# A change to a kernel

A Trainium2 kernel in Tile for eight cores. Each change is traced through the code before it is run; then its result is given, and at the end why.

## The inputs

From the reference program:

~~~python
kernel_name = 'mk_conv_seq_d1_conv_nchw512_3e84c6'
def setup_float32(seed: int = 0):
    np.random.seed(seed)
    _w = jnp.asarray
    def _rec_inputs():
        import jax
        import jax.numpy as jnp
        _gk = jax.random.key(0)
        x = -0.0001732 + 1 * jax.random.normal(jax.random.fold_in(_gk, 1), (4, 512, 48, 48), jnp.float32)
        return x
    x = _rec_inputs()
    def _L0_conv_setup():
        import math
        import jax, jax.numpy as jnp
        import numpy as np
        EPS = 1e-05
        NUM_GROUPS = 32
        def _group_norm(x, scale, bias):
            b, c, h, w = x.shape
            xr = x.reshape(b, NUM_GROUPS, c // NUM_GROUPS, h, w)
            mean = xr.mean(axis=(2, 3, 4), keepdims=True)
            var = xr.var(axis=(2, 3, 4), keepdims=True)
            xn = ((xr - mean) * jax.lax.rsqrt(var + EPS)).reshape(b, c, h, w)
            return xn * scale[None, :, None, None] + bias[None, :, None, None]
        key = jax.random.key(0)
        ks = jax.random.split(key, 4)
        B, C, H, W = (4, 512, 48, 48)
        return {'x': jax.random.normal(ks[0], (B, C, H, W), dtype=jnp.float32), 'gn_scale': jnp.ones((C,), dtype=jnp.float32), 'gn_bias': jnp.zeros((C,), dtype=jnp.float32), 'qkv_w': jax.random.normal(ks[1], (3 * C, C), dtype=jnp.float32) * (1.0 / math.sqrt(C)), 'qkv_b': jnp.zeros((3 * C,), dtype=jnp.float32), 'proj_w': jax.random.normal(ks[2], (C, C), dtype=jnp.float32) * (1.0 / math.sqrt(C)), 'proj_b': jnp.zeros((C,), dtype=jnp.float32), 'num_heads': 8}
    _L0_conv_all = _L0_conv_setup()
    _L0_conv_in = {k: v for k, v in _L0_conv_all.items() if k in ('gn_scale', 'gn_bias', 'qkv_w', 'qkv_b', 'proj_w', 'proj_b', )}
    del _L0_conv_all
    return {
        "x": x,
        "L0_conv_gn_scale": _L0_conv_in["gn_scale"],
        "L0_conv_gn_bias": _L0_conv_in["gn_bias"],
        "L0_conv_qkv_w": _L0_conv_in["qkv_w"],
        "L0_conv_qkv_b": _L0_conv_in["qkv_b"],
        "L0_conv_proj_w": _L0_conv_in["proj_w"],
        "L0_conv_proj_b": _L0_conv_in["proj_b"],
    }
def setup_inputs():
    return {k: jnp.asarray(v).astype(jnp.bfloat16) for k, v in setup_float32(0).items()}
~~~

## The kernel

This version passes the check below.

~~~python
import numpy as np
from concourse import mybir
import concourse.bass as bass
from concourse.libnrt import PhysicalAddress, get_dma_mask_from_physical, logical_to_physical_core_id
from concourse.masks import make_identity
BF = mybir.dt.bfloat16
F16 = mybir.dt.float16
F32 = mybir.dt.float32
I32 = mybir.dt.int32
ACT = mybir.ActivationFunctionType
ALU = mybir.AluOpType
ET = mybir.EngineType
AX = mybir.AxisListType
T = 1152
NT = T // 128
CHUNKS = [(0, 256), (256, 256), (512, 256), (768, 256), (1024, 128)]
VW = 65
KV = T + NT * 2 * VW
SCALE = float(np.float16(1.0 / np.sqrt(np.sqrt(64.0)))) ** 2
GROUP = [list(range(8))]
def input_shard_spec():
    return {"x": (("core_a", "core_b"), None, "hbm", None)}
def _phys(arm, rank):
    lg = arm.logical - arm.logical % 8 + rank
    return logical_to_physical_core_id(lg, arm.node_id_4 & 1, trn_type="TRN2")
def _route(arm, rank, engines=16):
    me, to = arm.pa.phys, _phys(arm, rank)
    free = get_dma_mask_from_physical(me, to)
    mine = [e for e in range(16) if free >> e & 1][:engines]
    pa = PhysicalAddress.from_phys(to)
    return dict(pid=pa.pnc, routing_id=pa.rid, dma_engine_mask=sum(1 << e for e in mine)), len(mine)
def kernel(tc, ins, outs):
    nc = tc.nc
    x_in = ins["x"][0].rearrange("(ct p) h w -> p ct (h w)", p=128)
    gsc, gbi = ins["L0_conv_gn_scale"], ins["L0_conv_gn_bias"]
    qkv_w, qkv_b = ins["L0_conv_qkv_w"], ins["L0_conv_qkv_b"]
    proj_w, proj_b = ins["L0_conv_proj_w"], ins["L0_conv_proj_b"]
    out = outs[0]
    import contextlib
    with contextlib.ExitStack() as es:
        P = lambda name, bufs: es.enter_context(tc.sbuf_pool(name=name, bufs=bufs))
        cst = P("cst", 1)
        wpool = P("wnat", 3)
        ppool = P("pexp", 13)
        npool = P("norm", 2)
        spool = P("small", 1)
        apool = P("aT", 3)
        S_ps = es.enter_context(tc.psum_pool(name="S", bufs=2))
        F_ps = es.enter_context(tc.psum_pool(name="F", bufs=1))
        A_ps = es.enter_context(tc.psum_pool(name="A", bufs=1))
        x_sb = cst.tile([128, 4, T], BF, name="x_sb")
        xn = cst.tile([128, 4, T], BF, name="xn")
        wT = [cst.tile([128, 4, 384], BF, name=f"wT{h}") for h in range(4)]
        pT = cst.tile([128, 4, 512], BF, name="pT")
        q_sb = [cst.tile([128, T], F16, name=f"q{h}") for h in range(4)]
        kv_own = [cst.tile([128, KV], F16, name=f"kvo{h}") for h in range(4)]
        kv_par = [cst.tile([128, KV], F16, name=f"kvp{h}") for h in range(4)]
        SENDS = [(4, w) for _, w in CHUNKS[:4]] + [(2, CHUNKS[4][1])] * 2
        recv = [cst.tile([128, 7, n * w], BF, name=f"recv{g}") for g, (n, w) in enumerate(SENDS)]
        stat = cst.tile([128, 8], F32, name="stat")
        stat_par = cst.tile([128, 8], F32, name="stat_par")
        ident = cst.tile([128, 128], BF, name="ident")
        G = cst.tile([128, 128], F32, name="G")
        vecs = cst.tile([128, 32], F32, name="vecs")
        vb = cst.tile([128, 512], BF, name="vb")
        rows = cst.tile([20, 128], BF, name="rows")
        colf = cst.tile([128, 20], F32, name="colf")
        recs = cst.tile([128, 5, 4, 4], F32, name="recs")
        flags = [cst.tile([1, 1], I32, name=f"flag{i}") for i in range(2)]
        cc = es.enter_context(tc.collective(
            replica_groups=GROUP, sems=11,
            shared_outs=[stat_par[:]] + [t[:] for t in kv_par] + [t[:] for t in recv]))
        sems = cc.sems
        w_view = qkv_w.rearrange("(s h p) c -> p h s c", s=3, h=4, p=128)
        pw_view = proj_w.rearrange("(o p) c -> p o c", p=128)
        for ct in range(4):
            nc.sync.dma_start(out=x_sb[:, ct, :], in_=x_in[:, ct, :])
        wn = [None] * 4
        def load_w(h):
            wn[h] = wpool.tile([128, 3, 512], BF, name=f"wn{h}", tag="wn")
            if h > 1:
                nc.gpsimd.tensor_copy(wn[h][:, 0, 0:1], stat_par[:, 0:1])
            nc.sync.dma_start(out=wn[h][:], in_=w_view[:, h])
        load_w(0)
        nc.sync.dma_start(out=rows[0:4, :], in_=gsc.rearrange("(c p) -> c p", p=128))
        nc.sync.dma_start(out=rows[4:8, :], in_=gbi.rearrange("(c p) -> c p", p=128))
        nc.sync.dma_start(out=rows[8:16, :], in_=qkv_b[0:1024].rearrange("(c p) -> c p", p=128))
        nc.sync.dma_start(out=rows[16:20, :], in_=proj_b.rearrange("(c p) -> c p", p=128))
        nc.sync.dma_start(out=vb[:], in_=qkv_b[1024:1536].rearrange("(o c) -> o c", o=1).broadcast_to([128, 512]))
        load_w(1)
        pwn = wpool.tile([128, 4, 512], BF, name="pwn", tag="pwn", bufs=1)
        oneb = spool.tile([128, 1], BF, name="oneb")
        nc.vector.memset(oneb[:], 1.0)
        one = spool.tile([128, 1], F32, name="one")
        nc.vector.memset(one[:], 1.0)
        seen = spool.tile([128, 2, 1], F32, name="seen")
        warm = spool.tile([128, 1], F32, name="warm")
        nc.scalar.activation(out=warm[:], in_=one[:], func=ACT.Sqrt)
        make_identity(nc, ident[:])
        nc.gpsimd.memset(G[:], 1.0 / 32.0)
        Gv = G[:].rearrange("p (g c) -> p g c", c=16)
        nc.gpsimd.affine_select(out=Gv, in_=Gv, compare_op=ALU.is_ge, fill=0.0, base=0,
                                pattern=[[-16, 8], [0, 16]], channel_multiplier=1)
        nc.gpsimd.affine_select(out=Gv, in_=Gv, compare_op=ALU.is_ge, fill=0.0, base=15,
                                pattern=[[16, 8], [0, 16]], channel_multiplier=-1)
        for h in range(4):
            ones = kv_own[h][:, T:].rearrange("p (j d) -> p j d", d=VW)[:, :, 64:65]
            nc.gpsimd.memset(ones, 1.0)
        bn = spool.tile([128, 4, 3, 6], F32, name="bn")
        junk = spool.tile([128, T], BF, name="junk")
        acc = spool.tile([128, 2], F32, name="acc")
        sq = spool.tile([128, 4], F32, name="sq")
        st = stat[:].rearrange("p (c k) -> p c k", k=2)
        nc.scalar.activation(out=junk[:], in_=x_sb[:, 1, :], func=ACT.Identity, accum_out=acc[:, 0:1])
        nc.scalar.activation(out=junk[:], in_=x_sb[:, 1, :], func=ACT.Square, accum_out=acc[:, 1:2])
        for ct in (0, 2, 3):
            for c in range(3):
                nc.vector.bn_stats(out=bn[:, ct, c, :], in_=x_sb[:, ct, c * 384:(c + 1) * 384])
            nc.vector.bn_aggr(out=st[:, ct, :], in_=bn[:, ct])
            nc.vector.scalar_tensor_tensor(out=st[:, ct, 1:2], in0=st[:, ct, 0:1], scalar=st[:, ct, 0:1],
                                           in1=st[:, ct, 1:2], op0=ALU.mult, op1=ALU.add)
        nc.gpsimd.tensor_scalar(out=st[:, 1, :], in0=acc[:], scalar1=1.0 / T, scalar2=0.0, op0=ALU.mult, op1=ALU.add)
        def send_pair(dst, src, sem):
            for arm in tc.SwitchCoreId([ET.Pool], n=128):
                r, n = _route(arm, arm.logical % 8 ^ 1)
                assert n == 16
                cc.remote_dma(dst, src, remote_sem=sem, **r)
            cc.wait_inc(sem, 16, acquire=[dst])
        send_pair(stat_par[:], stat[:], sems[0])
        load_w(2)
        load_w(3)
        nc.gpsimd.tensor_copy(pwn[:, 0, 0:1], stat_par[:, 0:1])
        nc.sync.dma_start(out=pwn[:], in_=pw_view)
        def bank_pair(dt=F32, n=512):
            return [F_ps.tile([128, n], dt, name=f"F{b}", tag=f"F{b}")[:] for b in range(2)]
        def s_pair(dt=F32, n=512):
            t = S_ps.tile([128, 2, n], dt, name="S", tag="S")
            return [t[:, b, :] for b in range(2)]
        def normalize(ct, lo, n, eng):
            o, i_ = xn[:, ct, lo:lo + n], x_sb[:, ct, lo:lo + n]
            if eng is nc.scalar:
                nc.scalar.activation(out=o, in_=i_, func=ACT.Identity, scale=ga[:, ct:ct + 1], bias=gb[:, ct:ct + 1])
            else:
                eng.tensor_scalar(out=o, in0=i_, scalar1=ga[:, ct:ct + 1], scalar2=gb[:, ct:ct + 1],
                                  op0=ALU.mult, op1=ALU.add)
        with tc.manual_schedule(engines={ET.PE, ET.Activation}):
            TR = 66.0
            def w_fill(h, copies, pair=bank_pair):
                st = {}
                def tr(k):
                    if k == 0:
                        st["ps"] = pair(BF, 1024)
                    for ct in range(4):
                        o = k % 2 * 512 + ct * 128
                        nc.tensor.transpose(st["ps"][k // 2][:, o:o + 128], wn[h][:, k, ct * 128:(ct + 1) * 128], ident[:])
                    if k == 2:
                        for i, copy in enumerate(copies):
                            copy(wT[h][:, :, i * 128:(i + 1) * 128],
                                 st["ps"][i // 2][:, i % 2 * 512:i % 2 * 512 + 512].rearrange("p (c o) -> p c o", c=4))
                return [(4 * TR + 200, lambda k=k: tr(k)) for k in range(3)]
            def p_fill():
                st = {}
                def tr(ct):
                    if ct == 0:
                        st["ps"] = bank_pair(BF, 1024)
                    for o in range(4):
                        nc.tensor.transpose(st["ps"][ct // 2][:, (ct % 2 * 4 + o) * 128:(ct % 2 * 4 + o + 1) * 128],
                                            pwn[:, o, ct * 128:(ct + 1) * 128], ident[:])
                    if ct % 2:
                        nc.vector.tensor_copy(pT[:, ct - 1:ct + 1, :].rearrange("p c o -> p (c o)"), st["ps"][ct // 2])
                return [(4 * TR + 200, lambda ct=ct: tr(ct)) for ct in range(4)]
            def run(fill):
                for _, fn in fill:
                    fn()
            cps = s_pair(BF, 1024)[0]
            nc.tensor.transpose(cps[:, 0:20], rows[:], ident[0:20, 0:20])
            nc.scalar.copy(colf[:], cps[:, 0:20])
            gam, bet, bqk, pbf = colf[:, 0:4], colf[:, 4:8], colf[:, 8:16], colf[:, 16:20]
            late = []
            run(w_fill(0, [nc.scalar.copy] * 2 + [lambda *a: late.append(a)], s_pair))
            def warm_up(n):
                for _ in range(n):
                    nc.tensor.matmul(wps[0][:, 0:256], lhsT=ident[:], rhs=x_sb[:, 0, 0:256], start=True, stop=True)
            wps = bank_pair()
            warm_up(2)
            gps = A_ps.tile([128, 512], F32, name="av0")
            nc.tensor.matmul(gps[:, 0:8], lhsT=G[:], rhs=stat[:], start=True, stop=False)
            warm_up(1)
            nc.tensor.matmul(gps[:, 0:8], lhsT=G[:], rhs=stat_par[:], start=False, stop=True)
            warm_up(12)
            sm4 = lambda name: spool.tile([128, 4], F32, name=name)
            gm = gps[:, 0:8].rearrange("p (c k) -> p c k", k=2)
            msq, var, sd, rs, ga, mg, nb, gb = map(sm4, ["msq", "var", "sd", "rs", "ga", "mg", "nb", "gb"])
            nc.scalar.activation(out=msq[:], in_=gm[:, :, 0], func=ACT.Square)
            nc.vector.tensor_tensor(out=var[:], in0=gm[:, :, 1], in1=msq[:], op=ALU.subtract)
            nc.vector.tensor_scalar(out=var[:], in0=var[:], scalar1=0.0, scalar2=1e-5, op0=ALU.max, op1=ALU.add)
            nc.scalar.activation(out=sd[:], in_=var[:], func=ACT.Sqrt)
            nc.scalar.activation(out=warm[:], in_=sd[:, 0:1], func=ACT.Exp, scale=-1.0)
            nc.vector.tensor_tensor(out=mg[:], in0=gm[:, :, 0], in1=gam, op=ALU.mult)
            nc.vector.reciprocal(out=rs[:], in_=sd[:])
            nc.vector.tensor_tensor(out=ga[:], in0=rs[:], in1=gam, op=ALU.mult)
            nc.vector.tensor_tensor(out=nb[:], in0=rs[:], in1=mg[:], op=ALU.mult)
            nc.vector.tensor_tensor(out=gb[:], in0=bet, in1=nb[:], op=ALU.subtract)
            for ct in range(4):
                normalize(ct, 0, 256, nc.scalar if ct == 3 else nc.vector)
            for ct in range(4):
                normalize(ct, 512, 640, nc.gpsimd)
            for ct in range(2):
                normalize(ct, 256, 256, nc.vector)
            ROWS = [slice(0, 64), slice(64, 128)]
            paused = set()
            def order(ps):
                with tc.high_priority():
                    nc.vector.tensor_copy(seen[:, 0, :], ps[0][:, 0:1])
                    nc.vector.tensor_copy(seen[:, 1, :], ps[1][:, 0:1])
            def proj_fill(jobs, full=False, act="", pair=bank_pair):
                st = {}
                ops = []
                for flip in range(1 if full else 2):
                    for ct in range(4):
                        for i in range(max(map(len, jobs))):
                            ops.append((ct, flip, i))
                def mm(ct, flip, i):
                    for r in range(2):
                        b = r ^ flip
                        if i >= len(jobs[b]):
                            continue
                        rw, (kind, h, a, n) = slice(0, 128) if full else ROWS[r], jobs[b][i]
                        o = sum(j[3] for j in jobs[b][:i])
                        dst = st["ps"][b][:, o:o + n]
                        if kind == "v":
                            e0 = 256 + (a % 128)
                            lhsT, rhs = xn[rw, ct, a // 128 * 128:a // 128 * 128 + 128], wT[h][rw, ct, e0:e0 + n]
                        else:
                            s0 = 0 if kind == "q" else 128
                            lhsT, rhs = wT[h][rw, ct, s0:s0 + 128], xn[rw, ct, a:a + n]
                        nc.tensor.matmul(dst, lhsT=lhsT, rhs=rhs, start=(ct == 0 and flip == 0 and i == 0),
                                         stop=(ct == 3 and (full or flip == 1)), skip_group_check=True)
                def drain(eng):
                    for b in range(2):
                        o = i = 0
                        while i < len(jobs[b]):
                            kind, h, a, n = jobs[b][i]
                            if kind == "v":
                                m = 1
                                while n == 128 and i + m < len(jobs[b]) and jobs[b][i + m][0] == "v":
                                    m += 1
                                j0, e0, ne = a // 128, a % 128 // 64, n // 64
                                dst = kv_own[h][:, T:].rearrange("p (j e d) -> p j e d", e=2, d=VW)
                                bias = vb[:, h * 128 + a % 128:h * 128 + a % 128 + n]
                                bias = bias.rearrange("p (o e d) -> p o e d", o=1, d=64).broadcast_to([128, m, ne, 64])
                                nc.vector.tensor_tensor(
                                    out=dst[:, j0:j0 + m, e0:e0 + ne, 0:64],
                                    in0=st["ps"][b][:, o:o + m * n].rearrange("p (j e d) -> p j e d", j=m, d=64),
                                    in1=bias, op=ALU.add)
                            else:
                                m = 1
                                si = 0 if kind == "q" else 1
                                dst, src = (q_sb, kv_own)[si][h][:, a:a + n], st["ps"][b][:, o:o + n]
                                bias = bqk[:, si * 4 + h:si * 4 + h + 1]
                                if kind in eng:
                                    nc.scalar.activation(out=dst, in_=src, func=ACT.Identity, bias=bias)
                                else:
                                    nc.vector.tensor_scalar(out=dst, in0=src, scalar1=bias, scalar2=None, op0=ALU.add)
                            o += m * n
                            i += m
                def step(k):
                    if k == 0:
                        st["ps"] = pair()
                    mm(*ops[k])
                    if not full and 2 * (k + 1) == len(ops):
                        order(st["ps"])
                    if k + 1 == len(ops):
                        drain(act)
                def cost(op):
                    ns = [sum(e[3] for e in j) for j in jobs]
                    return 0.0 if op[2] else (sum(ns) if full else max(ns)) * 0.52
                fns = [(cost(ops[k]), lambda k=k: step(k)) for k in range(len(ops))]
                if not full:
                    paused.add(fns[len(ops) // 2 - 1][1])
                return fns
            q = lambda h, a, n: [("q", h, a, n)]
            k_ = lambda h, a, n: [("k", h, a, n)]
            v = lambda h, *js: [("v", h, j * 128, 128) for j in js]
            def send_kv(h):
                send_pair(kv_par[h][:], kv_own[h][:], sems[1 + h])
            units = [(0, c) for c in range(4)] + [(h, c) for h in range(1, 4) for c in range(3)]
            units += [(h, 3) for h in range(1, 4)] + [(h, 4) for h in range(4)]
            unit = {hc: u for u, hc in enumerate(units)}
            P_t, S_t, AV, aT, an_t = {}, {}, {}, {}, {}
            def steps_of(u):
                w = CHUNKS[units[u][1]][1]
                n = 512 // w
                return [(u, list(range(j, min(j + n, 18)))) for j in range(0, 18, n)]
            def kt(h, j):
                t = kv_own[h] if j < NT else kv_par[h]
                return t[:, j % NT * 128:(j % NT + 1) * 128]
            def vt(h, j):
                t = kv_own[h] if j < NT else kv_par[h]
                return t[:, T:].rearrange("p (j e d) -> p j e d", e=2, d=VW)[:, j % NT]
            def QK(st_):
                u, js = st_
                h, c = units[u]
                lo, w = CHUNKS[c]
                s_t = S_t[u, js[0]] = S_ps.tile([128, 2, 512], F32, name="S", tag="S")
                for i, j in enumerate(js):
                    k = kt(h, j)
                    for e, rw in enumerate(ROWS):
                        nc.tensor.matmul(s_t[:, e, i * w:(i + 1) * w], lhsT=k[rw], rhs=q_sb[h][rw, lo:lo + w],
                                         start=True, stop=True, skip_group_check=True)
            def EXP(st_):
                u, js = st_
                n = len(js) * CHUNKS[units[u][1]][1]
                p = P_t[u, js[0]] = ppool.tile([128, 2, 512], BF, name="P")
                nc.scalar.activation(out=p[:, :, 0:n], in_=S_t.pop((u, js[0]))[:, :, 0:n], func=ACT.Exp, scale=SCALE)
            def AVM(st_):
                u, js = st_
                h, c = units[u]
                w = CHUNKS[c][1]
                nt = w // 128
                if js[0] == 0:
                    AV[u] = [A_ps.tile([128, 512], F32, name=f"av{r}") for r in range(2)]
                p = P_t.pop((u, js[0]))
                for i, j in enumerate(js):
                    v = vt(h, j)
                    for e in range(2):
                        for t in range(nt):
                            n = e * nt + t
                            o = i * w + t * 128
                            for r, rw in enumerate(ROWS):
                                nc.tensor.matmul(AV[u][r][:, n * VW:(n + 1) * VW], lhsT=p[rw, e, o:o + 128],
                                                 rhs=v[rw, e, :], start=(j == 0 and n == 0), stop=(j == 17),
                                                 skip_group_check=True)
                if js[-1] == 17:
                    with tc.high_priority():
                        norm(u)
            def norm(u):
                nt = CHUNKS[units[u][1]][1] // 128
                n = 2 * nt
                a0, a1 = AV.pop(u)
                tmp = npool.tile([128, 4 * VW], F32, name="tmp")
                nc.vector.tensor_copy(tmp[:, 0:n * VW], a1[:, 0:n * VW])
                sm = npool.tile([128, 4, VW], F32, name="sm")
                nc.vector.tensor_tensor(out=sm[:, 0:n].rearrange("p n d -> p (n d)"), in0=a0[:, 0:n * VW],
                                        in1=tmp[:, 0:n * VW], op=ALU.add)
                h, c = units[u]
                rec = recs[:, c, h, :].rearrange("p (n o) -> p n o", o=1)
                nc.vector.reciprocal(out=rec[:, 0:n], in_=sm[:, 0:n, 64:65])
                an = an_t[u] = npool.tile([128, 2, 2, 64], BF, name="an", bufs=4)
                nc.vector.tensor_tensor(out=an[:, 0:nt].rearrange("p t e d -> p e t d"),
                                        in0=sm[:, 0:n, 0:64].rearrange("p (e t) d -> p e t d", e=2),
                                        in1=rec[:, 0:n].rearrange("p (e t) o -> p e t o", e=2).broadcast_to([128, 2, nt, 64]),
                                        op=ALU.mult)
            def a_fill(hcs, s=False):
                def go():
                    ps = s_pair(BF, 1024)[0] if s else F_ps.tile([128, 1024], BF, name="F0", tag="F0")[:]
                    o = 0
                    for h, c in hcs:
                        w = CHUNKS[c][1]
                        if c not in aT:
                            aT[c] = apool.tile([128, 4, 256], BF, name=f"aT{c % 4}", bufs=1)
                        an = an_t.pop(unit[h, c])
                        for t in range(w // 128):
                            nc.tensor.transpose(ps[:, o + t * 128:o + (t + 1) * 128],
                                                an[:, t].rearrange("p e d -> p (e d)"), ident[:])
                        o += w
                    o = 0
                    for h, c in hcs:
                        w = CHUNKS[c][1]
                        nc.vector.tensor_copy(aT[c][:, h, 0:w], ps[:, o:o + w])
                        o += w
                return [(200 + TR * sum(CHUNKS[c][1] // 128 for _, c in hcs), go)]
            def flag_fill(i, cs):
                def go():
                    n = 2 * CHUNKS[cs[0]][1] // 128
                    r = recs[:, cs[0]:cs[-1] + 1, :, 0:n]
                    m = len(cs) * 4 * n
                    bad = npool.tile([128, 2, 64], BF, name="bad")
                    b = [bad[:, k, 0:m].rearrange("p (c h n) -> p c h n", c=len(cs), h=4) for k in range(2)]
                    nc.vector.tensor_scalar(out=b[0], in0=r, scalar1=1e18, scalar2=None, op0=ALU.is_gt)
                    nc.vector.scalar_tensor_tensor(out=b[1], in0=r, scalar=1e-30, in1=b[0], op0=ALU.is_lt, op1=ALU.add)
                    ps = F_ps.tile([128, 512], F32, name="F0", tag="F0")[:] if i < 1 else s_pair()[0]
                    nc.tensor.matmul(ps[0:1, 0:m], lhsT=oneb[:], rhs=bad[:, 1, 0:m], start=True, stop=True)
                    nc.vector.tensor_reduce(out=flags[i][:], in_=ps[0:1, 0:m], op=ALU.max, axis=AX.X)
                return [(300, go)]
            def slow_softmax(c):
                lo, w = CHUNKS[c]
                pieces = [(kv, a, min(512, T - a)) for kv in (kv_own, kv_par) for a in range(0, T, 512)]
                flat = [wn[i][:].rearrange("p s c -> p (s c)") for i in range(1, 4)]
                def row(transposed, j):
                    if j < 12:
                        return flat[2 * transposed][:, j * 128:j * 128 + 128]
                    j += 6 * transposed - 12
                    return flat[1][:, j * 128:j * 128 + 128]
                for h in range(4):
                    for t in range(w // 128):
                        q0 = lo + t * 128
                        an = npool.tile([128, 2, 64], BF, name="an_s")
                        for e, rw in enumerate(ROWS):
                            def scores(i):
                                kv, a, n = pieces[i]
                                ps = F_ps.tile([128, 512], F32, name=f"F{i % 2}", tag=f"F{i % 2}")
                                nc.tensor.matmul(ps[:, 0:n], lhsT=q_sb[h][rw, q0:q0 + 128], rhs=kv[h][rw, a:a + n],
                                                 start=True, stop=True)
                                return ps[:, 0:n]
                            top = npool.tile([128, 8], F32, name="top")
                            for i in range(6):
                                nc.vector.tensor_reduce(out=top[:, i:i + 1], in_=scores(i), op=ALU.max, axis=AX.X)
                            nc.vector.tensor_reduce(out=top[:, 6:7], in_=top[:, 0:6], op=ALU.max, axis=AX.X)
                            nc.vector.tensor_scalar(out=top[:, 7:8], in0=top[:, 6:7], scalar1=-SCALE, scalar2=None,
                                                    op0=ALU.mult)
                            for i in range(6):
                                sc = scores(i)
                                kv, a, n = pieces[i]
                                for j in range(n // 128):
                                    g = (i // 3) * NT + a // 128 + j
                                    nc.scalar.activation(out=row(0, g), in_=sc[:, j * 128:j * 128 + 128], func=ACT.Exp,
                                                         scale=SCALE, bias=top[:, 7:8])
                            for b in range(3):
                                ps = F_ps.tile([128, 1024], BF, name="F0", tag="F0")
                                for j in range(6):
                                    nc.tensor.transpose(ps[:, j * 128:j * 128 + 128], row(0, 6 * b + j), ident[:])
                                to = flat[2][:, b * 768:b * 768 + 768] if b < 2 else flat[1][:, 768:1536]
                                nc.vector.tensor_copy(to, ps[:, 0:768])
                            ps = F_ps.tile([128, 512], F32, name="F1", tag="F1")
                            for j in range(18):
                                nc.tensor.matmul(ps[:, 0:VW], lhsT=row(1, j), rhs=vt(h, j)[:, e, :],
                                                 start=j == 0, stop=j == 17)
                            nc.vector.reciprocal(out=top[:, 0:1], in_=ps[:, 64:65])
                            nc.vector.tensor_scalar(out=an[:, e, :], in0=ps[:, 0:64], scalar1=top[:, 0:1], scalar2=None,
                                                    op0=ALU.mult)
                        ps = F_ps.tile([128, 1024], BF, name="F0", tag="F0")
                        nc.tensor.transpose(ps[:, 0:128], an[:].rearrange("p e d -> p (e d)"), ident[:])
                        nc.vector.tensor_copy(aT[c][:, h, t * 128:t * 128 + 128], ps[:, 0:128])
            def y_of(c, lo_oc, n):
                lo, w = CHUNKS[c]
                o = 4 * lo + lo_oc * w
                return xn[:].rearrange("p c t -> p (c t)")[:, o:o + n * w]
            def slow_proj(c):
                lo, w = CHUNKS[c]
                for oc in range(4):
                    ps = F_ps.tile([128, 512], F32, name=f"F{oc % 2}", tag=f"F{oc % 2}")
                    for h in range(4):
                        nc.tensor.matmul(ps[:, 0:w], lhsT=pT[:, h, oc * 128:(oc + 1) * 128], rhs=aT[c][:, h, 0:w],
                                         start=h == 0, stop=h == 3)
                    nc.vector.scalar_tensor_tensor(out=y_of(c, oc, 1), in0=ps[:, 0:w], scalar=pbf[:, oc:oc + 1],
                                                   in1=x_sb[:, oc, lo:lo + w], op0=ALU.add, op1=ALU.add)
            bads = {}
            GUARDS = [ET.PE, ET.Activation, ET.DVE]
            def load_flag(i):
                bads[i] = nc.values_load(flags[i][:], engines=GUARDS,
                                         skip_runtime_bounds_check_because="only compared with zero")
            def guard(i, cs):
                with tc.If(bads[i] != 0, label=f"guard{i}"):
                    for c in cs:
                        slow_softmax(c)
                        slow_proj(c)
            def hint(i):
                tc.mark_branch_hint_location(f"guard{i}", bads[i], GUARDS)
            lst = {}
            def last_fill(hs):
                c = len(CHUNKS) - 1
                lo, w = CHUNKS[c]
                def go():
                    if 0 in hs:
                        lst["ps"] = bank_pair()
                        for oc in range(4):
                            nc.tensor.matmul(lst["ps"][oc % 2][:, oc // 2 * w:(oc // 2 + 1) * w], lhsT=ident[:],
                                             rhs=x_sb[:, oc, lo:lo + w], start=oc < 2, stop=False, skip_group_check=True)
                    for oc in range(4):
                        for h in hs:
                            nc.tensor.matmul(lst["ps"][oc % 2][:, oc // 2 * w:(oc // 2 + 1) * w],
                                             lhsT=pT[:, h, oc * 128:(oc + 1) * 128], rhs=aT[c][:, h, 0:w],
                                             start=False, stop=h == 3, skip_group_check=True)
                    if 3 in hs:
                        for oc in range(4):
                            o, i = y_of(c, oc, 1), lst["ps"][oc % 2][:, oc // 2 * w:(oc // 2 + 1) * w]
                            if oc % 2:
                                nc.scalar.activation(out=o, in_=i, func=ACT.Identity, bias=pbf[:, oc:oc + 1])
                            else:
                                nc.vector.tensor_scalar(out=o, in0=i, scalar1=pbf[:, oc:oc + 1], scalar2=None, op0=ALU.add)
                return [(200 + (4 * len(hs) + (4 if 0 in hs else 0)) * TR, go)]
            def o_fill(c, ocs, full=False):
                lo, w = CHUNKS[c]
                st = {}
                ops = [(h, flip, i) for flip in range(1 if full else 2) for h in range(4) for i in range(len(ocs) // 2)]
                def step(k):
                    h, flip, i = ops[k]
                    if k == 0:
                        st["ps"] = bank_pair()
                    for r in range(2):
                        b, rw = r ^ flip, slice(0, 128) if full else ROWS[r]
                        oc = ocs[2 * i + b]
                        nc.tensor.matmul(st["ps"][b][:, i * w:(i + 1) * w], lhsT=pT[rw, h, oc * 128:(oc + 1) * 128],
                                         rhs=aT[c][rw, h, 0:w], start=(h == 0 and flip == 0 and i == 0),
                                         stop=(h == 3 and (full or flip == 1)), skip_group_check=True)
                    if not full and 2 * (k + 1) == len(ops):
                        order(st["ps"])
                    if k + 1 == len(ops):
                        for i in range(len(ocs)):
                            nc.vector.scalar_tensor_tensor(
                                out=y_of(c, ocs[i], 1), in0=st["ps"][i % 2][:, i // 2 * w:(i // 2 + 1) * w],
                                scalar=pbf[:, ocs[i]:ocs[i] + 1], in1=x_sb[:, ocs[i], lo:lo + w],
                                op0=ALU.add, op1=ALU.add)
                fns = [(w * 0.52, lambda k=k: step(k)) for k in range(len(ops))]
                paused.add(fns[len(ops) // 2 - 1][1])
                return fns
            def gather(g):
                c, ocs = (g, range(4)) if g < 4 else (4, range(2 * g - 8, 2 * g - 6))
                lo, w = CHUNKS[c]
                sem = sems[5 + g]
                y = y_of(c, ocs[0], len(ocs))
                for arm in tc.SwitchCoreId([ET.Pool, ET.SP], n=512):
                    rank = arm.logical % 8
                    if rank == 0:
                        total = 0
                        for r in range(1, 8):
                            total += bin(get_dma_mask_from_physical(_phys(arm, r), arm.pa.phys)).count("1")
                        cc.wait_inc(sem, total, acquire=[recv[g][:]])
                        for r in range(8):
                            o = out[r // 2].rearrange("(oc p) h w -> p oc (h w)", p=128)
                            o = o[:, ocs[0]:ocs[-1] + 1, r % 2 * T + lo: r % 2 * T + lo + w]
                            src = (y if r == 0 else recv[g][:, r - 1, :]).rearrange("p (oc w) -> p oc w", w=w)
                            nc.sync.dma_start(out=o, in_=src)
                    else:
                        rt, n = _route(arm, 0)
                        cc.remote_dma(recv[g][:, rank - 1, :], y, remote_sem=sem, **rt)
            OWN = 3
            allsteps = [steps_of(u) for u in range(len(units))]
            seq = [allsteps[u][i] for i in range(4) for u in range(OWN)]
            for u in range(OWN):
                seq += allsteps[u][4:]
            for u in range(OWN, len(units)):
                seq += allsteps[u]
            avseq = [s_ for u in range(len(units)) for s_ in allsteps[u]]
            pos = {(s_[0], s_[1][0]): i for i, s_ in enumerate(seq)}
            n = len(seq)
            last = {u: max(i for i, s_ in enumerate(seq) if s_[0] == u) for u in range(len(units))}
            end = {units[u]: last[u] for u in last}
            queue = []
            def at(step, pieces):
                queue.append((step, pieces))
            call = lambda fn, *a: [(0, lambda: fn(*a))]
            def a_pair():
                return [A_ps.tile([128, 512], F32, name=f"av{b}")[:] for b in range(2)]
            at(0, proj_fill([k_(0, 512, 256), k_(0, 768, 256)], True, pair=a_pair))
            at(0, proj_fill([v(0, 0, 1, 2, 3), v(0, 4, 5, 6, 7)], True))
            at(0, proj_fill([k_(0, 1024, 128), v(0, 8)], True, pair=a_pair))
            at(0, call(send_kv, 0))
            at(0, proj_fill([q(0, 768, 256), []], True))
            at(end[0, 3] + 4, a_fill([(0, c) for c in range(4)]))
            for h in range(1, 3):
                at(end[h, 2] + 4, a_fill([(h, c) for c in range(3)]))
            for h in range(1, 4):
                at(0, w_fill(h, [nc.vector.tensor_copy] * 3))
                at(0, proj_fill([q(h, 0, 512), k_(h, 0, 512)]))
                at(0, proj_fill([v(h, 0, 1, 2, 3), v(h, 4, 5, 6, 7)]))
                at(0, proj_fill([k_(h, 512, 512), q(h, 512, 256) + k_(h, 1024, 128) + v(h, 8)]))
                at(0, call(send_kv, h))
            at(0, p_fill())
            at(0, proj_fill([q(0, 1024, 128) + q(1, 768, 384), q(2, 768, 384)]))
            at(0, proj_fill([q(3, 768, 256), q(3, 1024, 128)], True))
            for c in range(3):
                at(end[3, c] + 4, a_fill([(3, c)]))
                at(end[3, c] + 4, o_fill(c, [0, 1]))
                at(end[3, c] + 4, o_fill(c, [2, 3]))
            at(end[2, 3] + 4, a_fill([(1, 3), (2, 3)]))
            t = end[3, 3] + 3
            at(t, flag_fill(0, range(4)))
            at(t, a_fill([(3, 3)]))
            at(t, o_fill(3, [0, 1]))
            at(t + 2, call(load_flag, 0))
            at(t + 2, call(hint, 0))
            at(t, o_fill(3, [2, 3]))
            at(t + 7, call(guard, 0, range(4)))
            for c in range(4):
                at(t + 7, call(gather, c))
            at(end[1, 4] + 4, a_fill([(0, 4), (1, 4)]))
            at(end[2, 4] + 3, a_fill([(2, 4)]))
            at(end[2, 4] + 3, last_fill(range(3)))
            state = {"ops": [], "t": 0, "credit": 0.0}
            def pump(g, budget):
                state["credit"] = min(state["credit"], 350.0) + budget
                while True:
                    if not state["ops"]:
                        nxt = next((e for e in queue if e[0] <= g), None)
                        if nxt is None or (sum(c for c, _ in nxt[1]) and g < state["t"]):
                            return
                        queue.remove(nxt)
                        state["ops"] = list(nxt[1])
                    cost, fn = state["ops"][0]
                    if cost and state["credit"] <= 0:
                        return
                    state["busy"] = state.get("busy", 0) + cost
                    fn()
                    state["credit"] -= cost
                    state["ops"].pop(0)
                    if fn in paused:
                        paused.discard(fn)
                        return
                    if not state["ops"]:
                        if state.pop("busy"):
                            state["t"] = g + (3 if g > 6 else 0)
            run(proj_fill([q(0, 0, 256), k_(0, 0, 256)], True, act="q"))
            nc.scalar.copy(*late[0])
            for ct in range(2, 4):
                normalize(ct, 256, 256, nc.vector)
            run(proj_fill([q(0, 256, 256), k_(0, 256, 256)], True, pair=s_pair))
            QK(seq[0])
            run(proj_fill([q(0, 512, 256), []], True))
            QK(seq[1])
            ai = hold = 0
            for g in range(n):
                EXP(seq[g])
                if g + 2 < n:
                    QK(seq[g + 2])
                budget = 1060.0 if g < 4 else 650.0
                for _ in range(2 if g > 4 else 0):
                    if ai < n and g >= hold and pos[avseq[ai][0], avseq[ai][1][0]] <= g - 1:
                        AVM(avseq[ai])
                        if avseq[ai][1][-1] == 17:
                            hold = g + 2
                        ai += 1
                        budget -= 264.0
                pump(g, budget)
            while ai < n:
                AVM(avseq[ai])
                ai += 1
            g = n + 10
            while queue or state["ops"]:
                pump(g, 10.0 ** 6)
                g += 10
            run(a_fill([(3, 4)], True))
            run(flag_fill(1, [4]))
            run(last_fill([3]))
            load_flag(1)
            guard(1, [4])
            gather(4)
            gather(5)
~~~

## The check

Each version is built for the chip and then run in the instruction-level simulator with its race detector on. The run must end, and the outputs must be finite and agree with the reference within bounds. A version can fail by a data race, a semaphore race, a deadlock, NaN or inf, wrong values, a read of memory that it has not written, or a refusal by the build. The simulator fills memory that was never written with NaN and refuses most reads of bytes that still belong to an earlier tile. Tile gives a tile its slot at its first write; tiles of one tag take their slots in the order in which the code first writes them, while other ready work may be reordered; a deadlock over slots is found when the kernel is built. The race detector takes semaphore waits and drains, with what follows from them, as order. Queue order serves between TensorE's matmuls and transposes, except in the row-tile case below; on another engine it does not order a compute instruction's write after an earlier compute instruction's read, whatever the distance. It also counts as data races, when nothing orders them, two engines on one PSUM bank and 32-partition quadrant, reads included; two matmuls from different row tiles of one tiling mode into one bank and quadrant; and two Pool instructions in which different Q7 cores both read or both write the same 16 partitions, the cores being counted from each operand's start partition. A wait on an engine's compute instruction covers its earlier compute instructions. Most reads of SBUF or PSUM bytes last written under another tensor's name are refused, padding included.

## Change 1, to the kernel above

~~~diff
--- before.py
+++ after.py
@@ -7,6 +7,7 @@
 F16 = mybir.dt.float16
 F32 = mybir.dt.float32
 I32 = mybir.dt.int32
+I16 = mybir.dt.int16
 ACT = mybir.ActivationFunctionType
 ALU = mybir.AluOpType
 ET = mybir.EngineType
@@ -65,8 +66,8 @@
         vb = cst.tile([128, 512], BF, name="vb")
         rows = cst.tile([20, 128], BF, name="rows")
         colf = cst.tile([128, 20], F32, name="colf")
-        recs = cst.tile([128, 5, 4, 4], F32, name="recs")
-        flags = [cst.tile([1, 1], I32, name=f"flag{i}") for i in range(2)]
+        ok_i = cst.tile([1, 1], I32, name="ok_i")
+        ok_m = cst.tile([128, 1], I16, name="ok_m")
         cc = es.enter_context(tc.collective(
             replica_groups=GROUP, sems=11,
             shared_outs=[stat_par[:]] + [t[:] for t in kv_par] + [t[:] for t in recv]))
@@ -89,8 +90,12 @@
         nc.sync.dma_start(out=vb[:], in_=qkv_b[1024:1536].rearrange("(o c) -> o c", o=1).broadcast_to([128, 512]))
         load_w(1)
         pwn = wpool.tile([128, 4, 512], BF, name="pwn", tag="pwn", bufs=1)
-        oneb = spool.tile([128, 1], BF, name="oneb")
-        nc.vector.memset(oneb[:], 1.0)
+        ones_r = spool.tile([1, 128], F32, name="ones_r")
+        nc.vector.memset(ones_r[:], 1.0)
+        halves = spool.tile([128, 2], BF, name="halves")
+        nc.vector.memset(halves[:], 0.0)
+        nc.vector.memset(halves[0:64, 0:1], 1.0)
+        nc.vector.memset(halves[64:128, 1:2], 1.0)
         one = spool.tile([128, 1], F32, name="one")
         nc.vector.memset(one[:], 1.0)
         seen = spool.tile([128, 2, 1], F32, name="seen")
@@ -343,8 +348,7 @@
                 sm = npool.tile([128, 4, VW], F32, name="sm")
                 nc.vector.tensor_tensor(out=sm[:, 0:n].rearrange("p n d -> p (n d)"), in0=a0[:, 0:n * VW],
                                         in1=tmp[:, 0:n * VW], op=ALU.add)
-                h, c = units[u]
-                rec = recs[:, c, h, :].rearrange("p (n o) -> p n o", o=1)
+                rec = npool.tile([128, 4, 1], F32, name="rec")
                 nc.vector.reciprocal(out=rec[:, 0:n], in_=sm[:, 0:n, 64:65])
                 an = an_t[u] = npool.tile([128, 2, 2, 64], BF, name="an", bufs=4)
                 nc.vector.tensor_tensor(out=an[:, 0:nt].rearrange("p t e d -> p e t d"),
@@ -353,12 +357,13 @@
                                         op=ALU.mult)
             def a_fill(hcs, s=False):
                 def go():
+                    safe = state.get("safe")
                     ps = s_pair(BF, 1024)[0] if s else F_ps.tile([128, 1024], BF, name="F0", tag="F0")[:]
                     o = 0
                     for h, c in hcs:
                         w = CHUNKS[c][1]
                         if c not in aT:
-                            aT[c] = apool.tile([128, 4, 256], BF, name=f"aT{c % 4}", bufs=1)
+                            aT[c] = apool.tile([128, 4, w], BF, name=f"aT{c}", bufs=1)
                         an = an_t.pop(unit[h, c])
                         for t in range(w // 128):
                             nc.tensor.transpose(ps[:, o + t * 128:o + (t + 1) * 128],
@@ -367,22 +372,52 @@
                     o = 0
                     for h, c in hcs:
                         w = CHUNKS[c][1]
-                        nc.vector.tensor_copy(aT[c][:, h, 0:w], ps[:, o:o + w])
+                        if safe:
+                            nc.vector.copy_predicated(out=aT[c][:, h, 0:w], mask=ok_m[:].broadcast_to([128, w]),
+                                                      data=ps[:, o:o + w])
+                        else:
+                            nc.vector.tensor_copy(aT[c][:, h, 0:w], ps[:, o:o + w])
                         o += w
                 return [(200 + TR * sum(CHUNKS[c][1] // 128 for _, c in hcs), go)]
-            def flag_fill(i, cs):
+            LIMIT = 60.0
+            sq_buf = lambda i: junk[:] if i % 2 else wn[1][:].rearrange("p s c -> p (s c)")[:, 0:T]
+            sources = [q_sb[h][:] for h in range(4)] + [kv[h][:, 0:T] for h in range(4) for kv in (kv_own, kv_par)]
+            nmax = spool.tile([128, 12], F32, name="nmax")
+            def square(i):
+                nc.gpsimd.tensor_tensor(out=sq_buf(i), in0=sources[i], in1=sources[i], op=ALU.mult)
+            def norm_fill(i):
                 def go():
-                    n = 2 * CHUNKS[cs[0]][1] // 128
-                    r = recs[:, cs[0]:cs[-1] + 1, :, 0:n]
-                    m = len(cs) * 4 * n
-                    bad = npool.tile([128, 2, 64], BF, name="bad")
-                    b = [bad[:, k, 0:m].rearrange("p (c h n) -> p c h n", c=len(cs), h=4) for k in range(2)]
-                    nc.vector.tensor_scalar(out=b[0], in0=r, scalar1=1e18, scalar2=None, op0=ALU.is_gt)
-                    nc.vector.scalar_tensor_tensor(out=b[1], in0=r, scalar=1e-30, in1=b[0], op0=ALU.is_lt, op1=ALU.add)
-                    ps = F_ps.tile([128, 512], F32, name="F0", tag="F0")[:] if i < 1 else s_pair()[0]
-                    nc.tensor.matmul(ps[0:1, 0:m], lhsT=oneb[:], rhs=bad[:, 1, 0:m], start=True, stop=True)
-                    nc.vector.tensor_reduce(out=flags[i][:], in_=ps[0:1, 0:m], op=ALU.max, axis=AX.X)
-                return [(300, go)]
+                    ps = F_ps.tile([128, 512], F32, name="F1", tag="F1")
+                    for j in range(NT):
+                        nc.tensor.matmul(ps[:, 2 * j:2 * j + 2], lhsT=sq_buf(i)[:, j * 128:(j + 1) * 128], rhs=halves[:],
+                                         start=True, stop=True, skip_group_check=True)
+                    nc.vector.tensor_reduce(out=nmax[:, i:i + 1], in_=ps[:, 0:2 * NT], op=ALU.max, axis=AX.X)
+                return [(NT * TR, go)]
+            def flag_fill():
+                st = {}
+                def go1():
+                    mx = spool.tile([128, 2], F32, name="mx")
+                    mb = spool.tile([128, 2], BF, name="mb")
+                    nc.vector.tensor_reduce(out=mx[:, 0:1], in_=nmax[:, 0:4], op=ALU.max, axis=AX.X)
+                    nc.vector.tensor_reduce(out=mx[:, 1:2], in_=nmax[:, 4:12], op=ALU.max, axis=AX.X)
+                    nc.vector.tensor_scalar(out=mb[:], in0=mx[:], scalar1=1e30, scalar2=None, op0=ALU.min)
+                    ps = F_ps.tile([128, 512], F32, name="F0", tag="F0")
+                    for k in range(2):
+                        nc.tensor.matmul(ps[0:1, k * 128:k * 128 + 128], lhsT=mb[:, k:k + 1], rhs=ident[:],
+                                         start=True, stop=True, skip_group_check=True)
+                    top = spool.tile([1, 2], F32, name="top2")
+                    okf = st["okf"] = spool.tile([1, 1], F32, name="okf")
+                    nc.vector.tensor_reduce(out=top[:], in_=ps[0:1, 0:256].rearrange("p (k t) -> p k t", k=2),
+                                            op=ALU.max, axis=AX.X)
+                    nc.vector.tensor_scalar(out=top[:, 0:1], in0=top[:, 0:1], scalar1=1e-3, scalar2=None, op0=ALU.max)
+                    nc.vector.tensor_scalar(out=okf[:], in0=top[:, 1:2], scalar1=top[:, 0:1], scalar2=(LIMIT / SCALE) ** 2,
+                                            op0=ALU.mult, op1=ALU.is_le)
+                    nc.vector.tensor_copy(ok_i[:], okf[:])
+                def go2():
+                    ps = F_ps.tile([128, 512], F32, name="F1", tag="F1")
+                    nc.tensor.matmul(ps[:, 0:1], lhsT=ones_r[:], rhs=st["okf"][:], start=True, stop=True)
+                    nc.vector.tensor_copy(ok_m[:], ps[:, 0:1])
+                return [(400, go1)], [(200, go2)]
             def slow_softmax(c):
                 lo, w = CHUNKS[c]
                 pieces = [(kv, a, min(512, T - a)) for kv in (kv_own, kv_par) for a in range(0, T, 512)]
@@ -436,27 +471,16 @@
                 lo, w = CHUNKS[c]
                 o = 4 * lo + lo_oc * w
                 return xn[:].rearrange("p c t -> p (c t)")[:, o:o + n * w]
-            def slow_proj(c):
-                lo, w = CHUNKS[c]
-                for oc in range(4):
-                    ps = F_ps.tile([128, 512], F32, name=f"F{oc % 2}", tag=f"F{oc % 2}")
-                    for h in range(4):
-                        nc.tensor.matmul(ps[:, 0:w], lhsT=pT[:, h, oc * 128:(oc + 1) * 128], rhs=aT[c][:, h, 0:w],
-                                         start=h == 0, stop=h == 3)
-                    nc.vector.scalar_tensor_tensor(out=y_of(c, oc, 1), in0=ps[:, 0:w], scalar=pbf[:, oc:oc + 1],
-                                                   in1=x_sb[:, oc, lo:lo + w], op0=ALU.add, op1=ALU.add)
-            bads = {}
             GUARDS = [ET.PE, ET.Activation, ET.DVE]
-            def load_flag(i):
-                bads[i] = nc.values_load(flags[i][:], engines=GUARDS,
-                                         skip_runtime_bounds_check_because="only compared with zero")
-            def guard(i, cs):
-                with tc.If(bads[i] != 0, label=f"guard{i}"):
-                    for c in cs:
+            def guard():
+                for c in range(5):
+                    if c not in aT:
+                        aT[c] = apool.tile([128, 4, CHUNKS[c][1]], BF, name=f"aT{c}", bufs=1)
+                ok = nc.values_load(ok_i[:], engines=GUARDS, skip_runtime_bounds_check_because="only compared with zero")
+                with tc.If(ok == 0):
+                    for c in range(5):
                         slow_softmax(c)
-                        slow_proj(c)
-            def hint(i):
-                tc.mark_branch_hint_location(f"guard{i}", bads[i], GUARDS)
+                state["safe"] = True
             lst = {}
             def last_fill(hs):
                 c = len(CHUNKS) - 1
@@ -560,21 +584,27 @@
             at(0, p_fill())
             at(0, proj_fill([q(0, 1024, 128) + q(1, 768, 384), q(2, 768, 384)]))
             at(0, proj_fill([q(3, 768, 256), q(3, 1024, 128)], True))
+            for i in range(12):
+                at(0, call(square, i))
+                if i:
+                    at(0, norm_fill(i - 1))
+            at(0, norm_fill(11))
+            flag1, flag2 = flag_fill()
+            at(0, flag1)
+            at(0, flag2)
+            at(0, call(guard))
             for c in range(3):
-                at(end[3, c] + 4, a_fill([(3, c)]))
-                at(end[3, c] + 4, o_fill(c, [0, 1]))
-                at(end[3, c] + 4, o_fill(c, [2, 3]))
+                t = end[3, c] + 4
+                at(t, a_fill([(3, c)]))
+                at(t, o_fill(c, [0, 1]))
+                at(t, o_fill(c, [2, 3]))
+                at(t, call(gather, c))
             at(end[2, 3] + 4, a_fill([(1, 3), (2, 3)]))
             t = end[3, 3] + 3
-            at(t, flag_fill(0, range(4)))
             at(t, a_fill([(3, 3)]))
             at(t, o_fill(3, [0, 1]))
-            at(t + 2, call(load_flag, 0))
-            at(t + 2, call(hint, 0))
             at(t, o_fill(3, [2, 3]))
-            at(t + 7, call(guard, 0, range(4)))
-            for c in range(4):
-                at(t + 7, call(gather, c))
+            at(t, call(gather, 3))
             at(end[1, 4] + 4, a_fill([(0, 4), (1, 4)]))
             at(end[2, 4] + 3, a_fill([(2, 4)]))
             at(end[2, 4] + 3, last_fill(range(3)))
@@ -631,9 +661,6 @@
                 pump(g, 10.0 ** 6)
                 g += 10
             run(a_fill([(3, 4)], True))
-            run(flag_fill(1, [4]))
             run(last_fill([3]))
-            load_flag(1)
-            guard(1, [4])
             gather(4)
             gather(5)
~~~

### Trace

1. Hunks in order.
 - Adds `I16`. Drops `recs` and `flags`; adds `ok_i` [1,1] I32 and `ok_m` [128,1] I16.
 - Drops `oneb`; adds `ones_r` and `halves`.
 - `norm`: `rec` becomes an `npool` tile (2 slots).
 - `a_fill`: `aT{c}` tags become separate, and the copy is predicated by `ok_m` once `state["safe"]` is set.
 - Twelve `square` (Pool, into `wn[1]` or `junk`) and `norm_fill` (PE, tag F1) entries, then `flag_fill` in two parts (F0, F1).
 - `slow_proj`, `load_flag` and `hint` go; there is one `guard()`.
 - Queue: the new entries stand before `a_fill([(3, c)])`, and each `gather(c)` follows its own `o_fill`s.
 - Tail: the second flag and guard are gone.

2. Space. The aT tags grow from 4×2048 to 4×2048+1024 B; `recs` (320 B) leaves. The total is roughly 207,000 of about 212,800 B, so it fits. PSUM is unchanged: S has 4 banks, F 2, A 2.

3. Are the bytes that the squares read all written? `q_sb[0]` gets 0–768 in the opening runs, then 768–1024 and 1024–1152. Heads 1 and 2 get 0–768 and then 768–1152; head 3 gets 768–1024 and 1024–1152. All are queued before `square(0)`. `kv_par[h]` is acquired by `cc.wait_inc(sem, 16, acquire=[dst])` in `send_kv(h)`, also earlier. `wn[1]` is free of transposes between `w_fill(1)` and the guard, and its name does not change. Closed by list order and tile dependencies.

4. Operands. `square` takes SBUF only, as the Trainium skill's PSUM page requires of GpSimd. The `norm_fill` matmuls write columns 2j, 2j+1 of F1, each with `start=True`; only bits are cleared, not data, so j=0..8 give 18 intact columns. `copy_predicated` has one PSUM input, and the page allows one. `ok_m` is written by `nc.vector.tensor_copy(ok_m[:], ps[:, 0:1])` before any safe fill.

5. Values. The limit is (60/0.125)² = 230,400; squared norms near 100 give products near 10⁴. So `ok`=1, the branch is not taken and the masked copy writes every element.

6. Could `gather(0)` block Pool on rank 0 ahead of the squares? Its block reads `y`, which needs `aT`, then `ok_m`, then all squares. That dependency closes it.

7. The new entries delay `a_fill([(3, c)])`, which releases `an` tiles (`bufs=4`). Does a slot arrive in time? Units of width 256 have 9 steps and those of width 128 have 5; n = 4·36+20 = 164. Ends: (2,2) 89, (3,0) 98, (3,1) 107, (3,2) 116, (1,3) 125, (2,3) 134, (3,3) 143, (0,4) 148, (1,4) 153, (2,4) 158, (3,4) 163. AVM finishes one step after each end, then pauses through `hold = g + 2`.

8. Running `pump`. Budget is 650 − 264 per AVM (1060 for g < 4); after an entry with cost, `state["t"] = g + 3` once g > 6, before that `g`. First trips:
 - g=0 ends the k fill with credit −5, g=2 ends the v fill, g=3 ends head 0 and runs `send_kv(0)`.
 - Head 1: `w_fill` ends at g=6, its projections at 10, 16 and 24.
 - Head 2: 30, 37, `a_fill` of head 0 at 40, then 46 and 52.
 - Head 3: 55, 62, 69, `a_fill` of head 1 at 72, last projection and `send_kv(3)` at 78.
 - `p_fill` ends at 83, the q fill for heads 0–2 at 89, the q fill for head 3 at 93, `a_fill` of head 2 at 96.

9. New entries. `square(0)` and `square(1)` cost 0 and run at 96. `norm_fill(0)` runs at 99 (credit 736 − 594 = 142), and so on every 3 steps: `norm_fill(5)` at 114, `norm_fill(11)` at 132. `flag1` runs at 135, `flag2` and `guard` at 138. Only then, by list order: `a_fill([(3,0)])` at 141.

10. After that each `o_fill` has 8 ops of 133 and is cut by `paused` after four, so it takes two steps: (0,[0,1]) at 144–145, (0,[2,3]) at 148–149, `gather(0)`, `a_fill([(3,1)])` at 152, the two `o_fill(1)` at 155–156 and 159–160, `gather(1)`, `a_fill([(3,2)])` at 163. `a_fill([(1,3),(2,3)])` stands behind those in the list, although eligible at 138.

11. Slots of `an`. Head 2's three were released at 96. The writes are (3,0) at 99, (3,1) at 108, (3,2) at 117 and (1,3) at 126: four live. (2,3), normed at 135, takes the slot released at 141. (3,3), normed at 144, takes the one released at 152. Now (3,2), (1,3), (2,3) and (3,3) fill all four; (0,4), normed at 149, must wait for the transposes of `a_fill([(3,2)])`.

12. Does a waiting `an` stop PE? It is written on DVE, and other ready work may pass it. But its write reads `sm[:, 0:n, 0:64]`, so it holds `sm`, which has two slots. (0,4) holds one and (1,4) the other. `sm` of (2,4), normed at 159, therefore needs `an` of (0,4) written. That `sm` instruction is the reader `in0=a0[:, 0:n * VW]`, so `av0` of (2,4) stays held; A_ps has `bufs=1`.

13. Next PE user of `av0`: (2,4) ends its AVM at g=159, `hold` = 161, and the first AVM of (3,4) comes at g=161. That matmul precedes the transposes of `a_fill([(3,2)])`, emitted by `pump` at 163. PE lies under `tc.manual_schedule(engines={ET.PE, ET.Activation})`, so its order stays as written.

14. The cycle: AVM(3,4) on PE waits for `av0`; `av0` waits for `sm`(2,4); that waits for `sm`(0,4) to be released by `an`(0,4); that waits for a slot released by `a_fill([(3,2)])` on PE, behind AVM(3,4). In the earlier version `a_fill([(3,0)])` was next near g=102, with nothing from 99 to 138 in front of it, so the ring drained.

15. How firm are the counts? From 99 onward the three-step gap, not credit, sets the times. `a_fill([(3,2)])` would have to come at least three steps earlier to be ahead of AVM(3,4), because AVM precedes `pump` within one g. The head-2 `a_fill` cannot precede g=93 by its own `end[2, 2] + 4`, and the simulated credits put it at 96. A slip of one or two steps leaves the cycle standing.

16. A second exposure: `an` of (2,3) is emitted at 135, before the `If` of 138, and its release comes after it. Whether that write may move past the block is not needed for the verdict.

17. Weighing: values, operands, initialisation and the gathers hold up. The slot cycle through `an`, `sm` and `av0` follows from fixed PE order, and would be met when the kernel is built. The forecast is a deadlock; the uncertainty is in the hand-run pump credits.

Verdict before the run: it deadlocks (chance of passing: 14 in 100).

### Result

The version deadlocked.

~~~text
concourse.bass_interp.DeadlockException: Deadlock detected!
Tile an_12485 (needed by I-12486, InstTensorTensor from kernel.py::354) is waiting for a slot of tag 'an' (without tag= or offset=, a tile's tag is its name) of pool 'norm' (bufs=4); all of that tag's slots are held by an_12318, an_4501, an_4754, an_5005.
Tile sm_13808 (needed by I-13809, InstTensorTensor from kernel.py::349) is waiting for a slot of tag 'sm' (without tag= or offset=, a tile's tag is its name) of pool 'norm' (bufs=2); all of that tag's slots are held by sm_12481, sm_13653.
Tile av0_14879 (needed by I-14881, InstMatmult from kernel.py::336) is waiting for a slot of tag 'av0' (without tag= or offset=, a tile's tag is its name) of pool 'A' (bufs=1); all of that tag's slots are held by av0_13689.
If the tiles on a line above must be live at the same time, raise bufs= for their tag or give some of them another tag.
Core 0, ins I-13658, InstTensorTensor from kernel.py::354 deadlocked waiting for instruction I-12486, InstTensorTensor from kernel.py::354 to start in instruction I-13658
Core 0, ins I-13811, InstReciprocal from kernel.py::352 deadlocked waiting for instruction I-13809, InstTensorTensor from kernel.py::349 to complete in instruction I-13811
Core 0, ins I-13813, InstTensorTensor from kernel.py::354 deadlocked waiting for instruction I-13811, InstReciprocal from kernel.py::352 to complete in instruction I-13813
Core 0, ins I-13813, InstTensorTensor from kernel.py::354 deadlocked waiting for instruction I-13809, InstTensorTensor from kernel.py::349 to complete in instruction I-13813
Core 0, ins I-13813, InstTensorTensor from kernel.py::354 deadlocked waiting for instruction I-13658, InstTensorTensor from kernel.py::354 to start in instruction I-13813
Core 0, ins I-14882, InstMatmult from kernel.py::336 deadlocked waiting for instruction I-14881, InstMatmult from kernel.py::336 to start in instruction I-14882
[cut]
~~~

## Trying a fix

Steps 11 to 14 found this cycle. an_12485 is unit (0,4), waiting behind four held `an` slots; sm_13808 and av0_13689 are (2,4); av0_14879 is (3,4), ahead of the releasing transposes on PE. Raising `bufs=4` keeps the change's single early guard in place.

~~~diff
--- before.py
+++ after.py
@@ -351,5 +351,5 @@
                 rec = npool.tile([128, 4, 1], F32, name="rec")
                 nc.vector.reciprocal(out=rec[:, 0:n], in_=sm[:, 0:n, 64:65])
-                an = an_t[u] = npool.tile([128, 2, 2, 64], BF, name="an", bufs=4)
+                an = an_t[u] = npool.tile([128, 2, 2, 64], BF, name="an", bufs=6)
                 nc.vector.tensor_tensor(out=an[:, 0:nt].rearrange("p t e d -> p e t d"),
                                         in0=sm[:, 0:n, 0:64].rearrange("p (e t) d -> p e t d", e=2),
~~~

With six slots (0,4) and (1,4) write `an` at once and free both `sm` slots. Only (2,4) waits, for the transposes emitted at 163; its `sm` is already written, so `av0` goes to (3,4) and PE moves on. (3,4) has the other `sm` slot. The cost is 1,024 B on about 208,000 of about 212,800. The main remaining risk is a fault in the guard or the predicated copy that the deadlock hid. Chance of passing: 75 in 100.

The patched version passed the check.

The pass bears out the cycle and shows no second fault under these inputs; the slow branch is not taken, and the patched version was not run on a chip. The patch cures the fault for 1,024 B and gives up no part of the change. "Only (2,4) waits" is false: (3,4), normed after the loop, also waits, for `a_fill([(1, 3), (2, 3)])`, but no AVM follows it. The message names no units; they are inferred.

## Why change 1 failed

The deciding rules are that a tile gets its slot at its first write and that PE keeps its written order under `tc.manual_schedule`. The first comes from the text of the check, the second from the code, and the message bears both out. Before the change, with the same `bufs=4`, `a_fill([(3, 0)])` was eligible at g=102 and the fills for c=1 and c=2 at 111 and 120, with no new entries in front.

On a chip. The build stops while the instructions are being ordered, so no program exists and nothing reaches a chip.

The trace in hindsight. The forecast was right. Steps 11 to 14 decided it, on the times of steps 8 to 10. The result settles the doubt over the hand-run credits: the three tags, their holders and the order of ids fit, with the large jump from an_5005 to an_12318 likely the guard block. It also bears on step 16: an_5005, likely (2,3), did get its slot. The patched version leaves every time of steps 8 to 10 as it was and changes only the slot count, so its pass supports the slot cycle as the whole fault.

To carry over. When entries with cost are queued ahead of the fills that release a ring of tiles, count the gap the pump adds after each one, and check that every release is still issued on the in-order engine before the work that waits for that slot, directly or through other tags.
